# A change to a kernel

A Trainium2 kernel in Tile for eight cores. Each change is traced through the code before it is run; then its result is given, and at the end why.

## The inputs

From the reference program:

~~~python
kernel_name = 'mk_adj_resnorm_d4_adj_r2_9e31ba'
~~~

The reference program's inputs, by name, type and shape, before any split over the cores:

~~~text
x: bfloat16 [4096, 64]
adj: bfloat16 [4096, 4096]
L0_gnn_W: bfloat16 [64, 64]
L0_gnn_b: bfloat16 [64]
L1_gnn_W: bfloat16 [64, 64]
L1_gnn_att_self: bfloat16 [8, 8]
L1_gnn_att_neigh: bfloat16 [8, 8]
L1_gnn_bias: bfloat16 [8, 8]
L2_gnn_weight: bfloat16 [4, 64, 64]
~~~

## The kernel

This version passes the check below.

~~~python
from concourse import mybir, bass
BF = mybir.dt.bfloat16
F32 = mybir.dt.float32
AF = mybir.ActivationFunctionType
ALU = mybir.AluOpType
AX = mybir.AxisListType
ET = mybir.EngineType
CORES = [list(range(8))]
POOL0 = {0: 2, 1: 1, 2: 1, 5: 3, 9: 4, 13: 3, 17: 1}
ACT4 = (5, 7, 9, 11)
EVACS = {2 * k + 1: (3 + (k + 1) // 2, (k + 1) % 2) for k in range(9)}
DMA_JT = [jt for jt in range(3, 32) if jt % 4 != 1 and jt != 27 or jt == 29]
FILL_AHEAD, ADD_AHEAD = 7, 4
EARLY = {jt: 1 for jt in DMA_JT if jt < 8}
BIG = 1.0e30
N_SAFE, S_SAFE = 30.0, 60.0
def input_shard_spec():
    return {"x": (("core_a", "core_b", "hbm"), None)}
def plan_units():
    plan = []
    for jt in range(32):
        n_act = 4 if jt in ACT4 else 3
        plan.append((n_act, POOL0.get(jt, 0), 4 - n_act if jt < 30 else 0))
    return plan
def kernel(tc, ins, outs):
    nc = tc.nc
    x, adj, out = ins["x"], ins["adj"], outs[0]
    V, S, G, T, SP = nc.vector, nc.scalar, nc.gpsimd, nc.tensor, nc.sync
    with tc.sbuf_pool(name="big", bufs=1) as big, tc.sbuf_pool(name="small", bufs=1) as sm, \
         tc.psum_pool(name="pa", bufs=1) as psa, tc.psum_pool(name="pb", bufs=5) as psb, \
         tc.manual_schedule(engines={ET.PE, ET.DVE, ET.Activation, ET.Pool, ET.SP}):
        wf_cm = tc.sbuf_pool(name="wf", bufs=1)
        wfp = wf_cm.__enter__()
        acp_cm = tc.sbuf_pool(name="acp", bufs=1)
        acp = acp_cm.__enter__()
        S.preload_act_table_set("natural_log_exp_and_others")
        a_n = [big.tile([128, 4, 512], BF, name=f"a_n{R}") for R in range(8)]
        at = [big.tile([128, 4, 512], BF, name=f"at{R}") for R in range(8)]
        ac = [acp.tile([128, 4, 512], BF, name=f"ac{R}") for R in range(8)]
        pid = SP.partition_id()
        adjc = adj[:, bass.ds(pid * 512, 512)].rearrange("(r t p) j -> p r t j", p=128, t=4)
        adjr = adj[bass.ds(pid * 512, 512), :].rearrange("(t p) j -> p t j", t=4)
        xb0 = sm.tile([128, 4, 64], BF, name="xb0")
        S.dma_start(out=xb0[:], in_=x[:, :].rearrange("(t p) f -> p t f", t=4))
        w0 = sm.tile([64, 64], BF, name="w0")
        S.dma_start(out=w0[:], in_=ins["L0_gnn_W"][:, :])
        w1 = sm.tile([64, 80], BF, name="w1")
        for R in range(8):
            SP.dma_start(out=ac[R][:], in_=adjc[:, R, :, :])
        for R in range(2):
            SP.dma_start(out=a_n[R][:], in_=adjr[:, :, R * 512:(R + 1) * 512])
        asn = sm.tile([64, 2], BF, name="asn")
        G.dma_start(out=asn[:, 0:1], in_=ins["L1_gnn_att_self"][:, :].rearrange("h d -> (h d)").unsqueeze(1))
        G.dma_start(out=asn[:, 1:2], in_=ins["L1_gnn_att_neigh"][:, :].rearrange("h d -> (h d)").unsqueeze(1))
        b0 = sm.tile([128, 64], BF, name="b0")
        G.dma_start(out=b0[:], in_=ins["L0_gnn_b"][:].unsqueeze(0).to_broadcast((128, 64)))
        G.dma_start(out=w1[:, 0:64], in_=ins["L1_gnn_W"][:, :])
        b1 = sm.tile([1, 64], BF, name="b1")
        G.dma_start(out=b1[:], in_=ins["L1_gnn_bias"][:, :].rearrange("h d -> (h d)").unsqueeze(0))
        w2 = sm.tile([64, 4, 64], BF, name="w2")
        G.dma_start(out=w2[:], in_=ins["L2_gnn_weight"][:, :, :].rearrange("k i o -> i k o"))
        ident = sm.tile([128, 128], BF, name="ident")
        V.memset(ident[:], 1.0)
        hm = sm.tile([64, 8], F32, name="hm")
        V.memset(hm[:], 1.0)
        G.affine_select(out=ident[:], in_=ident[:], pattern=[[-1, 128]], compare_op=ALU.is_equal, fill=0.0, base=0, channel_multiplier=1)
        G.affine_select(out=hm[:], in_=hm[:], pattern=[[-8, 8]], compare_op=ALU.is_ge, fill=0.0, base=0, channel_multiplier=1)
        G.affine_select(out=hm[:], in_=hm[:], pattern=[[8, 8]], compare_op=ALU.is_ge, fill=0.0, base=7, channel_multiplier=-1)
        eps = sm.tile([128, 1], F32, name="eps")
        V.memset(eps[:], 1e-5)
        eps_x = sm.tile([128, 1], F32, name="eps_x")
        V.memset(eps_x[:], 1e-5 / 0.81)
        nbig = sm.tile([128, 1], F32, name="nbig")
        V.memset(nbig[:], -BIG)
        ones = sm.tile([128, 128], BF, name="ones")
        V.memset(ones[:], 1.0)
        zeros = sm.tile([128, 512], BF, name="zeros")
        V.memset(zeros[:], 0.0)
        sel = sm.tile([128, 4, 9], BF, name="sel")
        V.tensor_copy(out=sel[:], in_=ident[:].rearrange("p (q e) -> p q e", q=4)[:, :, 0:9])
        xwf = sm.tile([128, 4, 64], F32, name="xwf")
        xg = [[sm.tile([128, 8, 64], BF, name=f"xg{i}{q}") for q in range(4)] for i in range(3)]
        xo = sm.tile([128, 8, 4, 64], BF, name="xo")
        gth = sm.tile([128, 8, 4, 8], BF, name="gth")
        gv = sm.tile([128, 8, 4, 145], BF, name="gv")
        def half(tl, hf):
            return tl[:, 2 * hf:2 * hf + 2, :]
        pools = [sm]
        def small(name, shape, dt=F32):
            return pools[-1].tile(shape, dt, name=name)
        def warm(n, cols=512):
            pw = psb.tile([128, 512], F32, name="pt")
            for _ in range(n):
                T.matmul(pw[:, 0:cols], lhsT=ident[:], rhs=zeros[:, 0:cols], start=True, stop=True)
        def ln_stats(xin, st, mv):
            for t in range(4):
                V.bn_stats(out=st[:, t, :], in_=xin[:, t, :])
            for t in range(4):
                V.bn_aggr(out=mv[:, t, :], in_=st[:, t, :])
        def ln_rstd(mv, rs):
            S.activation(out=rs[:], in_=mv[:, :, 1], func=AF.Ln, bias=eps[:])
            S.activation(out=rs[:], in_=rs[:], func=AF.Exp, scale=-0.5)
        def ln_apply(xin, mean, rs, o, hf):
            for t in (2 * hf, 2 * hf + 1):
                V.tensor_scalar(out=o[:, t, :], in0=xin[:, t, :], scalar1=mean(t), scalar2=rs[:, t:t + 1], op0=ALU.subtract, op1=ALU.mult)
        shared = [gth[:], gv[:], xo[:]] + [g[:] for four in xg for g in four]
        first_cm = tc.collective(replica_groups=CORES, shared_outs=[gth[:], gv[:], xo[:]] + [g[:] for g in xg[0]], sems=7)
        cc = first_cm.__enter__()
        sems = list(cc.sems)
        if True:
            def ag(o, i, pattern=None):
                s = sems.pop()
                inc = cc.remote_dma_broadcast_einops(o, i, remote_sem=s, repeat=pattern or ("R P T F -> S P R T F" if len(i.shape) == 3 else "R P F -> S P R F"), sizes={"t": 4} if pattern else None)
                cc.wait_inc(s, inc, acquire=[o])
            pxt = psa.tile([64, 512], BF, name="b0")
            for t in range(4):
                T.transpose(pxt[:, t * 128:(t + 1) * 128], xb0[:, t, :], ident[:])
            xt0 = small("xt0", [64, 512], BF)
            V.tensor_copy(out=xt0[:], in_=pxt[:])
            pxw = psa.tile([128, 4, 64], F32, name="b1")
            for t in range(4):
                T.matmul(pxw[:, t, :], lhsT=xt0[:, t * 128:(t + 1) * 128], rhs=w0[:], start=True, stop=True)
            V.tensor_copy(out=xwf[:], in_=pxw[:])
            asel = small("asel", [64, 16], BF)
            V.tensor_tensor(out=asel[:, 0:8], in0=hm[:], in1=asn[:, 0:1].to_broadcast((64, 8)), op=ALU.mult)
            V.tensor_tensor(out=asel[:, 8:16], in0=hm[:], in1=asn[:, 1:2].to_broadcast((64, 8)), op=ALU.mult)
            b1x = small("b1x", [1, 4, 80], BF)
            V.memset(b1x[:], 0.0)
            V.tensor_copy(out=b1x[:, :, 0:64], in_=b1[:].unsqueeze(1).to_broadcast((1, 4, 64)))
            prow = psb.tile([128, 512], F32, name="pt")
            for R in range(5):
                for u in range(4):
                    T.matmul(prow[:], lhsT=ones[:], rhs=ac[R][:, u, :], start=R == 0 and u == 0, stop=R == 4 and u == 3)
            rows = [small(f"row{k}", [1, 512], BF) for k in range(2)]
            V.tensor_copy(out=rows[0][:], in_=prow[0:1, :])
            V.tensor_tensor(out=rows[1][:], in0=prow[0:1, :], in1=rows[0][:], op=ALU.subtract)
            pdeg = psa.tile([128, 4], F32, name="b2")
            T.matmul(pdeg[:], lhsT=ident[:], rhs=zeros[:, 0:4], start=True, stop=False, skip_group_check=True)
            warm(2)
            def deg_part(R):
                for u in range(4):
                    for t in range(4):
                        T.matmul(pdeg[:, t:t + 1], lhsT=ac[R][:, u, t * 128:(t + 1) * 128], rhs=ones[:, 0:1], start=False, stop=R == 7 and u == 3, skip_group_check=True)
            deg_part(5)
            warm(4)
            deg_part(6)
            for row in rows:
                for t in range(4):
                    T.matmul(pdeg[:, t:t + 1], lhsT=row[:, t * 128:(t + 1) * 128], rhs=ones[0:1, 0:1], start=False, stop=False, skip_group_check=True)
            warm(3)
            deg_part(7)
            warm(3)
            deg = small("deg", [128, 4])
            msk = small("msk", [128, 4])
            dinv = small("dinv", [128, 4])
            zb = small("zb", [128, 4, 64], BF)
            V.tensor_scalar(out=deg[:], in0=pdeg[:], scalar1=1.0, scalar2=1e-18, op0=ALU.add, op1=ALU.max)
            V.tensor_scalar(out=msk[:], in0=pdeg[:], scalar1=-1.0, scalar2=None, op0=ALU.is_gt)
            S.activation(out=deg[:], in_=deg[:], func=AF.Ln)
            S.activation(out=deg[:], in_=deg[:], func=AF.Exp, scale=-0.5)
            V.tensor_tensor(out=xwf[:], in0=xwf[:], in1=msk[:].unsqueeze(2).to_broadcast((128, 4, 64)), op=ALU.mult)
            for hf in range(2):
                V.tensor_tensor(out=half(zb, hf), in0=half(xwf, hf), in1=deg[:, 2 * hf:2 * hf + 2].unsqueeze(2).to_broadcast((128, 2, 64)), op=ALU.mult)
                for t in (2 * hf, 2 * hf + 1):
                    ag(xg[0][t][:], zb[:, t, :])
            V.tensor_tensor(out=dinv[:], in0=deg[:], in1=msk[:], op=ALU.mult)
            V.tensor_copy(out=a_n[2][:, 0, 0:1], in_=zb[:, 2, 0:1])
            for R in range(2, 8):
                SP.dma_start(out=a_n[R][:], in_=adjr[:, :, R * 512:(R + 1) * 512])
            def transposes(R, engs):
                for h2 in range(2):
                    pt = psb.tile([128, 2, 512], BF, name="pt")
                    for u in range(2):
                        for t in range(4):
                            T.transpose(pt[:, u, t * 128:(t + 1) * 128], a_n[R][:, t, (2 * h2 + u) * 128:(2 * h2 + u + 1) * 128], ident[:])
                    if engs[h2] == "v":
                        V.tensor_copy(out=at[R][:, 2 * h2:2 * h2 + 2, :], in_=pt[:])
                    else:
                        S.copy(out=at[R][:, 2 * h2:2 * h2 + 2, :], in_=pt[:])
            pcs = psa.tile([64, 256], F32, name="b1")
            T.matmul(pcs[:], lhsT=ones[0:64, 0:64], rhs=w2[:].rearrange("p k o -> p (k o)"), start=True, stop=True)
            pwt = psa.tile([64, 64], BF, name="b0")
            T.transpose(pwt[:], w1[:, 0:64], ident[0:64, 0:64])
            wt, wc = small("wt", [64, 64], BF), small("wc", [64, 256], BF)
            V.tensor_copy(out=wt[:], in_=pwt[:])
            V.scalar_tensor_tensor(out=wc[:], in0=pcs[:], scalar=-1.0 / 64, in1=w2[:].rearrange("p k o -> p (k o)"), op0=ALU.mult, op1=ALU.add)
            transposes(0, "va")
            pwa = psb.tile([64, 16], F32, name="pt")
            T.matmul(pwa[:], lhsT=wt[:], rhs=asel[:], start=True, stop=True)
            V.tensor_copy(out=w1[:, 64:80], in_=pwa[:])
            wrep = small("wrep", [64, 8, 128], BF)
            V.tensor_copy(out=wrep[:], in_=w1[:, 64:72].unsqueeze(2).to_broadcast((64, 8, 128)))
            warm(1)
            wtiles = {}
            def new_fill(jt):
                wtiles[jt, 0] = wfp.tile([128, 4, 512], BF, name="wf", bufs=9)
                return wtiles[jt, 0]
            def minus_big(eng, jt, w, q):
                if eng is V:
                    V.tensor_scalar(out=w[:, q, :], in0=at[jt // 4][:, jt % 4, :], scalar1=1.0, scalar2=BIG, op0=ALU.subtract, op1=ALU.mult)
                else:
                    S.activation(out=w[:, q, :], in_=at[jt // 4][:, jt % 4, :], func=AF.Identity, scale=BIG, bias=nbig[:])
            fills = [(jt, q) for jt in EARLY for q in range(EARLY[jt], 4)]
            def act_fills(lo, hi):
                for jt in EARLY:
                    if lo <= jt < hi:
                        w = new_fill(jt)
                        for q in range(EARLY[jt]):
                            minus_big(S, jt, w, q)
            def dve_fills(n):
                for jt, q in fills[:n]:
                    minus_big(V, jt, wtiles[jt, 0], q)
                del fills[:n]
            act_fills(0, 4)
            dve_fills(3)
            psum0 = [psa.tile([128, 64], F32, name=f"b{t}") for t in range(3)] + [psb.tile([128, 64], F32, name="pt")]
            for t in range(4):
                T.matmul(psum0[t][:], lhsT=ident[:], rhs=zb[:, t, :], start=True, stop=False)
            def spmm_order(n_first):
                return [(q, t) for q in range(n_first) for t in range(4)] + [(q, t) for t in range(4) for q in range(n_first, 4)]
            for k, (q, t) in enumerate(spmm_order(2)):
                for R in range(8):
                    T.matmul(psum0[t][:], lhsT=ac[R][:, q, t * 128:(t + 1) * 128], rhs=xg[0][q][:, R, :], start=False, stop=q == 3 and R == 7)
                if k == 3:
                    transposes(1, "va")
                    act_fills(4, 8)
                    dve_fills(6)
            acp_cm.__exit__(None, None, None)
            h0 = small("h0", [128, 4, 64])
            x1b = small("x1b", [128, 4, 64], BF)
            x1f = small("x1f", [128, 4, 64])
            st0, mv0, rs0 = small("st0", [128, 4, 6]), small("mv0", [128, 4, 2]), small("rs0", [128, 4])
            def tr_half(R, h2, eng):
                pt = psb.tile([128, 2, 512], BF, name="pt")
                for u in range(2):
                    for t in range(4):
                        T.transpose(pt[:, u, t * 128:(t + 1) * 128], a_n[R][:, t, (2 * h2 + u) * 128:(2 * h2 + u + 1) * 128], ident[:])
                (V.tensor_copy if eng == "v" else S.copy)(out=at[R][:, 2 * h2:2 * h2 + 2, :], in_=pt[:])
            for hf in range(2):
                pair = (2 * hf, 2 * hf + 1)
                for t in pair:
                    V.scalar_tensor_tensor(out=h0[:, t, :], in0=psum0[t][:], scalar=dinv[:, t:t + 1], in1=b0[:], op0=ALU.mult, op1=ALU.add)
                for t in pair:
                    V.scalar_tensor_tensor(out=h0[:, t, :], in0=h0[:, t, :], scalar=0.0, in1=xb0[:, t, :], op0=ALU.max, op1=ALU.add)
                for t in pair:
                    V.bn_stats(out=st0[:, t, :], in_=h0[:, t, :])
                for t in pair:
                    V.bn_aggr(out=mv0[:, t, :], in_=st0[:, t, :])
                ts = slice(2 * hf, 2 * hf + 2)
                S.activation(out=rs0[:, ts], in_=mv0[:, ts, 1], func=AF.Ln, bias=eps[:])
                S.activation(out=rs0[:, ts], in_=rs0[:, ts], func=AF.Exp, scale=-0.5)
                tr_half(2, hf, "a")
                if hf:
                    tr_half(3, 0, "a")
            acc = [psa.tile([128, 512], F32, name=("b0", "b1")[g]) for g in range(2)]
            for g in range(2):
                T.matmul(acc[g][:], lhsT=ident[:], rhs=zeros[:], start=True, stop=False, skip_group_check=True)
            po = psa.tile([128, 4, 72], F32, name="b2")
            T.matmul(po[:].rearrange("p t f -> p (t f)"), lhsT=ident[:], rhs=zeros[:, 0:288], start=True, stop=False, skip_group_check=True)
            pxt1 = psb.tile([64, 512], BF, name="pt")
            xt1 = small("xt1", [64, 512], BF)
            pf = psb.tile([128, 4, 80], F32, name="pt")
            T.matmul(pf[:].rearrange("p t f -> p (t f)"), lhsT=ones[0:1, :], rhs=b1x[:].rearrange("p t f -> p (t f)"), start=True, stop=False, skip_group_check=True)
            for hf in range(2):
                ln_apply(h0, lambda t: mv0[:, t, 0:1], rs0, x1b, hf)
                dve_fills(2 if hf == 0 else 1)
                for t in (2 * hf, 2 * hf + 1):
                    T.transpose(pxt1[:, t * 128:(t + 1) * 128], x1b[:, t, :], ident[:])
            for hf in range(2):
                V.tensor_copy(out=xt1[:, 256 * hf:256 * hf + 256], in_=pxt1[:, 256 * hf:256 * hf + 256])
                for t in (2 * hf, 2 * hf + 1):
                    T.matmul(pf[:, t, :], lhsT=xt1[:, t * 128:(t + 1) * 128], rhs=w1[:], start=False, stop=True, skip_group_check=True)
            beta, rr, thf = small("beta", [128, 4, 8]), small("rr", [128, 4, 8]), small("thf", [128, 4, 8])
            payt = small("payt", [128, 4, 8], BF)
            payv = small("payv", [128, 4, 145], BF)
            S.activation(out=thf[:], in_=pf[:, :, 72:80], func=AF.Exp, scale=-0.8)
            S.activation(out=beta[:], in_=pf[:, :, 72:80], func=AF.Exp)
            S.activation(out=rr[:], in_=pf[:, :, 64:72], func=AF.Exp, scale=0.8)
            big_n, flag = small("big_n", [128, 4, 16]), small("flag", [1, 1], mybir.dt.int32)
            flag_p = small("flag_p", [128, 1], BF)
            S.activation(out=big_n[:, :, 0:8], in_=pf[:, :, 64:72], func=AF.Square, scale=N_SAFE / S_SAFE)
            S.activation(out=big_n[:, :, 8:16], in_=pf[:, :, 72:80], func=AF.Square)
            V.tensor_scalar(out=payt[:], in0=thf[:], scalar1=-1.0, scalar2=None, op0=ALU.mult)
            ag(gth[:], payt[:])
            diag = small("diag", [128, 4, 4, 128], BF)
            def make_diag(k):
                if k >= 2:
                    G.tensor_tensor(out=diag[:, :, k, :], in0=ident[:].unsqueeze(1).to_broadcast((128, 4, 128)), in1=rr[:, :, 4 + k:5 + k].to_broadcast((128, 4, 128)), op=ALU.mult)
                    return
                for t in range(4):
                    V.tensor_scalar(out=diag[:, t, k, :], in0=ident[:], scalar1=rr[:, t, 4 + k:5 + k], scalar2=None, op0=ALU.mult)
            rb = [sm.tile([128, (4, 1)[g], 512], BF, name=f"rb{g}") for g in range(2)]
            def rb_pe(g, q):
                pr = psb.tile([128, 512], F32, name="pt")
                T.matmul(pr[:], lhsT=wrep[:, 4 * g + q, :], rhs=xt1[:], start=True, stop=True)
                S.activation(out=rb[g][:, q, :], in_=pr[:], func=AF.Exp, scale=0.8)
            for q in range(4):
                rb_pe(0, q)
            rb_pe(1, 0)
            payV = payv[:, :, 0:72].rearrange("p t (h e) -> p t h e", e=9)
            payD = payv[:, :, 72:144].rearrange("p t (h e) -> p t h e", e=9)
            fv = pf[:, :, 0:64].rearrange("p t (h d) -> p t h d", d=8)
            V.tensor_tensor(out=payV[:, :, :, 0:8], in0=fv, in1=beta[:].unsqueeze(3).to_broadcast((128, 4, 8, 8)), op=ALU.mult)
            V.tensor_copy(out=payV[:, :, :, 8], in_=beta[:])
            V.tensor_reduce(out=payv[:, :, 144], in_=big_n[:], axis=AX.X, op=ALU.max)
            V.tensor_tensor(out=payD, in0=payV, in1=thf[:].unsqueeze(3).to_broadcast((128, 4, 8, 9)), op=ALU.mult)
            make_diag(2)
            ag(gv[:], payv[:])
            make_diag(3)
            make_diag(1)
            wk_cm = tc.sbuf_pool(name="work", bufs=1)
            wk = wk_cm.__enter__()
            gthv = gth[:].rearrange("p r t h -> p (r t) h")
            def dve_ts(jt, g, qs):
                w = wtiles[jt, g]
                for q in qs:
                    src = w if g == 0 and jt in DMA_JT else rb[g]
                    V.tensor_scalar(out=w[:, q, :], in0=src[:, q, :], scalar1=gthv[:, jt, 4 * g + q:4 * g + q + 1], scalar2=0.0, op0=ALU.add, op1=ALU.max)
            def mask(jt, g, npool, n):
                w = wtiles[jt, g]
                a = at[jt // 4][:, jt % 4, :].unsqueeze(1)
                if npool:
                    G.tensor_tensor(out=w[:, 0:npool, :], in0=w[:, 0:npool, :], in1=a.to_broadcast((128, npool, 512)), op=ALU.mult)
                if n > npool:
                    V.tensor_tensor(out=w[:, npool:n, :], in0=w[:, npool:n, :], in1=a.to_broadcast((128, n - npool, 512)), op=ALU.mult)
            def act_unit(jt, k):
                pd = psb.tile([128, 512], F32, name="pt")
                for t in range(4):
                    T.matmul(pd[:, t * 128:(t + 1) * 128], lhsT=a_n[jt // 4][:, t, jt % 4 * 128:(jt % 4 + 1) * 128], rhs=diag[:, t, k, :], start=True, stop=True)
                S.activation(out=wtiles[jt, 1][:, k, :], in_=pd[:], func=AF.Relu, bias=gthv[:, jt, 4 + k:5 + k])
            def final(jt, g):
                w = wtiles[jt, g]
                for q in range(4):
                    h = 4 * g + q
                    T.matmul(acc[g][32 * q:32 * q + 9, :], lhsT=gv[:, jt // 4, jt % 4, 9 * h:9 * h + 9], rhs=w[:, q, :], start=False, stop=False, skip_group_check=True, tile_position=(0, 32 * q))
            def delta(jt):
                for t in range(4):
                    T.matmul(po[:, t, :], lhsT=at[jt // 4][:, jt % 4, t * 128:(t + 1) * 128], rhs=gv[:, jt // 4, jt % 4, 72:144], start=False, stop=False, skip_group_check=True)
            def fill(jt):
                w = new_fill(jt)
                minus_big(V, jt, w, 0)
                SP.dma_start(out=w[:, 1:4, :], in_=w[:, 0:1, :].to_broadcast((128, 3, 512)))
            def add(jt):
                G.dma_start(out=wtiles[jt, 0][:], in_=rb[0][:], accum_op=ALU.add)
            def exact_attention():
                with tc.sbuf_pool(name="exact", bufs=1) as ex:
                    xr, xh = ex.tile([128, 4, 64], BF, name="xr"), ex.tile([64, 512], BF, name="xh")
                    xat = ex.tile([64, 8, 512], BF, name="xat")
                    fj, nj = ex.tile([128, 8, 4, 8, 9], BF, name="fj"), ex.tile([128, 8, 4, 8], F32, name="nj")
                    own, num = ex.tile([128, 4, 8], F32, name="own"), ex.tile([128, 4, 8, 9], F32, name="num")
                    V.memset(fj[:], 1.0)
                    def project(lhs):
                        pn = psb.tile([128, 4, 80], F32, name="pt")
                        T.matmul(pn[:].rearrange("p t f -> p (t f)"), lhsT=ones[0:1, :], rhs=b1x[:].rearrange("p t f -> p (t f)"), start=True, stop=False, skip_group_check=True)
                        for t in range(4):
                            T.matmul(pn[:, t, :], lhsT=lhs[:, t * 128:(t + 1) * 128], rhs=w1[:], start=False, stop=True, skip_group_check=True)
                        return pn
                    V.tensor_copy(out=own[:], in_=project(xt1)[:, :, 64:72])
                    with tc.For_i(0, 8) as R:
                        V.tensor_copy(out=xr[:], in_=xo[:, bass.ds(R, 1), :, :].rearrange("p r t f -> p (r t) f"))
                        px = psb.tile([64, 512], BF, name="pt")
                        for t in range(4):
                            T.transpose(px[:, t * 128:(t + 1) * 128], xr[:, t, :], ident[:])
                        V.tensor_copy(out=xh[:], in_=px[:])
                        V.tensor_copy(out=xat[:, bass.ds(R, 1), :].rearrange("p r i -> p (r i)"), in_=xh[:])
                        pn = project(xh)
                        for t in range(4):
                            V.tensor_copy(out=fj[:, bass.ds(R, 1), t, :, 0:8].rearrange("p r h d -> p (r h) d"), in_=pn[:, t, 0:64].rearrange("p (h d) -> p h d", d=8))
                        V.tensor_copy(out=nj[:, bass.ds(R, 1), :, :].rearrange("p r t h -> p (r t) h"), in_=pn[:, :, 72:80])
                    wn, ws = ex.tile([64, 128], BF, name="wn"), ex.tile([64, 128], BF, name="ws")
                    fh, nh = ex.tile([128, 8, 4, 9], BF, name="fh"), ex.tile([128, 8, 4], F32, name="nh")
                    mx, m, dm = ex.tile([128, 8, 4], F32, name="mx"), ex.tile([128, 4], F32, name="m"), ex.tile([128, 4, 128], BF, name="dm")
                    srep, mrep = ex.tile([128, 512], F32, name="srep"), ex.tile([128, 512], F32, name="mrep")
                    neg, val = ex.tile([128, 4, 512], F32, name="neg"), ex.tile([128, 4, 512], F32, name="val")
                    wx, ah = ex.tile([128, 4, 512], BF, name="wx"), ex.tile([9, 512], BF, name="ah")
                    with tc.For_i(0, 8) as h:
                        hd = bass.ds(h, 1)
                        V.tensor_copy(out=ws[:], in_=wrep[:, hd, :].rearrange("p h e -> p (h e)"))
                        V.tensor_copy(out=wn[:], in_=w1[:, bass.ds(h + 72, 1)].to_broadcast((64, 128)))
                        V.tensor_copy(out=fh[:], in_=fj[:, :, :, hd, :].rearrange("p r t h e -> p r t (h e)"))
                        V.tensor_copy(out=nh[:], in_=nj[:, :, :, hd].rearrange("p r t h -> p r (t h)"))
                        for R in range(8):
                            pr = psb.tile([128, 512], F32, name="pt")
                            T.matmul(pr[:], lhsT=wn[:], rhs=xat[:, R, :], start=True, stop=True)
                            V.tensor_scalar(out=neg[:], in0=a_n[R][:], scalar1=1.0, scalar2=1.0e10, op0=ALU.subtract, op1=ALU.mult)
                            V.tensor_tensor(out=val[:], in0=neg[:], in1=pr[:].unsqueeze(1).to_broadcast((128, 4, 512)), op=ALU.add)
                            V.tensor_reduce(out=mx[:, R, :], in_=val[:], axis=AX.X, op=ALU.max)
                        V.tensor_reduce(out=m[:], in_=mx[:].rearrange("p r t -> p t r"), axis=AX.X, op=ALU.max)
                        V.tensor_tensor(out=m[:], in0=m[:], in1=own[:, :, hd].rearrange("p t h -> p (t h)"), op=ALU.add)
                        V.scalar_tensor_tensor(out=m[:], in0=m[:], scalar=0.2, in1=m[:], op0=ALU.mult, op1=ALU.max)
                        V.tensor_tensor(out=dm[:], in0=ident[:].unsqueeze(1).to_broadcast((128, 4, 128)), in1=m[:].unsqueeze(2).to_broadcast((128, 4, 128)), op=ALU.mult)
                        ps = psb.tile([128, 512], F32, name="pt")
                        T.matmul(ps[:], lhsT=ws[:], rhs=xt1[:], start=True, stop=True)
                        S.copy(out=srep[:], in_=ps[:])
                        pm = psb.tile([128, 512], F32, name="pt")
                        T.matmul(pm[:], lhsT=ones[:], rhs=dm[:].rearrange("p t e -> p (t e)"), start=True, stop=True)
                        S.copy(out=mrep[:], in_=pm[:])
                        ph = psb.tile([9, 512], F32, name="pt")
                        for R in range(8):
                            V.tensor_scalar(out=neg[:], in0=at[R][:], scalar1=1.0, scalar2=1.0e10, op0=ALU.subtract, op1=ALU.mult)
                            V.tensor_tensor(out=val[:], in0=srep[:].unsqueeze(1).to_broadcast((128, 4, 512)), in1=nh[:, R, :].unsqueeze(2).to_broadcast((128, 4, 512)), op=ALU.add)
                            V.scalar_tensor_tensor(out=val[:], in0=val[:], scalar=0.2, in1=val[:], op0=ALU.mult, op1=ALU.max)
                            V.tensor_tensor(out=val[:], in0=val[:], in1=mrep[:].unsqueeze(1).to_broadcast((128, 4, 512)), op=ALU.subtract)
                            V.tensor_tensor(out=val[:], in0=val[:], in1=neg[:], op=ALU.add)
                            S.activation(out=wx[:], in_=val[:], func=AF.Exp)
                            for u in range(4):
                                T.matmul(ph[:], lhsT=fh[:, R, u, :], rhs=wx[:, u, :], start=R == 0 and u == 0, stop=R == 7 and u == 3)
                        S.copy(out=ah[:], in_=ph[:])
                        pq = psb.tile([128, 4, 9], F32, name="pt")
                        for t in range(4):
                            T.matmul(pq[:, t, :], lhsT=ah[:, t * 128:(t + 1) * 128], rhs=ident[0:9, 0:9], start=True, stop=True)
                        V.tensor_copy(out=num[:, :, hd, :].rearrange("p t h e -> p t (h e)"), in_=pq[:])
                    V.tensor_copy(out=po[:], in_=num[:].rearrange("p t h e -> p t (h e)"))
            plan = plan_units()
            todo, ready, deltas = [], [], list(range(32))
            for jt in range(FILL_AHEAD):
                if jt in DMA_JT and jt not in EARLY:
                    fill(jt)
            for jt in range(ADD_AHEAD):
                if jt in DMA_JT:
                    add(jt)
            for jt in range(32):
                n_act, p0, p1 = plan[jt]
                if jt == 24:
                    unsafe = nc.values_load(flag[0:1, 0:1], engines=[ET.PE, ET.DVE, ET.Activation, ET.Pool, ET.SP], min_val=0, max_val=1)
                if jt + ADD_AHEAD in DMA_JT:
                    add(jt + ADD_AHEAD)
                ev = None
                if jt in EVACS:
                    R, h2 = EVACS[jt]
                    ev = psb.tile([128, 2, 512], BF, name="pt")
                    for u in range(2):
                        for t in range(4):
                            T.transpose(ev[:, u, t * 128:(t + 1) * 128], a_n[R][:, t, (2 * h2 + u) * 128:(2 * h2 + u + 1) * 128], ident[:])
                for g in range(2):
                    if (jt, g) not in wtiles:
                        wtiles[jt, g] = wk.tile([128, 4, 512], BF, name=f"w{g}", bufs=4 + 2 * g)
                for k in range(4 - n_act, 4):
                    act_unit(jt, k)
                dma = jt in DMA_JT
                new = [] if dma else [(jt, 0, p0, 4)]
                if jt + FILL_AHEAD in DMA_JT and jt + FILL_AHEAD not in EARLY:
                    fill(jt + FILL_AHEAD)
                if ev is not None:
                    V.tensor_copy(out=at[R][:, 2 * h2:2 * h2 + 2, :], in_=ev[:])
                dve_ts(jt, 0, range(4))
                if jt == 1:
                    make_diag(0)
                if jt == 14:
                    V.tensor_reduce(out=flag_p[:], in_=gv[:, :, :, 144], axis=AX.XY, op=ALU.max)
                    V.tensor_scalar(out=flag_p[:], in0=flag_p[:], scalar1=N_SAFE * N_SAFE, scalar2=None, op0=ALU.is_gt)
                if jt == 16:
                    pfl = psb.tile([1, 1], F32, name="pt")
                    T.matmul(pfl[:], lhsT=flag_p[:], rhs=ones[:, 0:1], start=True, stop=True)
                    V.tensor_scalar(out=flag[:], in0=pfl[:], scalar1=0.0, scalar2=None, op0=ALU.is_gt)
                if dma:
                    ready.append((jt, 0))
                if n_act < 4:
                    dve_ts(jt, 1, range(4 - n_act))
                    new.append((jt, 1, p1, 4 - n_act))
                else:
                    ready.append((jt, 1))
                for args in todo:
                    mask(*args)
                    ready.append(args[:2])
                todo = new
                if jt % 2 == 1:
                    while ready and ready[0][0] <= jt - (3 if jt < 31 else 2):
                        final(*ready.pop(0))
                    while jt > 2 and deltas and deltas[0] <= (jt - 1 if jt < 27 else jt + 2):
                        delta(deltas.pop(0))
            ag(xo[:], x1b[:])
            for t in range(4):
                G.tensor_scalar(out=x1f[:, t, :], in0=h0[:, t, :], scalar1=mv0[:, t, 0:1], scalar2=rs0[:, t:t + 1], op0=ALU.subtract, op1=ALU.mult)
            for args in todo:
                mask(*args)
                ready.append(args[:2])
            for d in deltas:
                delta(d)
            for args in ready:
                final(*args)
            wk_cm.__exit__(None, None, None)
            wf_cm.__exit__(None, None, None)
            tail_cm = tc.sbuf_pool(name="tail", bufs=1)
            pools.append(tail_cm.__enter__())
            first_cm.__exit__(None, None, None)
            second_cm = tc.collective(replica_groups=CORES, shared_outs=[g[:] for four in xg for g in four], sems=12)
            cc = second_cm.__enter__()
            sems = list(cc.sems)
            accs = [[small(f"accs{g}{hf}", [128, 256], BF) for hf in range(2)] for g in range(2)]
            h1 = small("h1", [128, 4, 64])
            x2f, x2b = small("x2f", [128, 4, 64]), small("x2b", [128, 4, 64], BF)
            st1, mv1, rs1 = small("st1", [128, 4, 6]), small("mv1", [128, 4, 2]), small("rs1", [128, 4])
            rden = small("rden", [128, 4, 8])
            for hf in range(2):
                V.tensor_copy(out=accs[0][hf][:], in_=acc[0][:, 256 * hf:256 * hf + 256])
            for hf in range(2):
                S.copy(out=accs[1][hf][:], in_=acc[1][:, 256 * hf:256 * hf + 256])
            for hf in range(2):
                for t in range(2):
                    for g in range(2):
                        T.matmul(po[:, 2 * hf + t, 36 * g:36 * g + 36], lhsT=accs[g][hf][:, t * 128:(t + 1) * 128], rhs=sel[:].rearrange("p q e -> p (q e)"), start=False, stop=True, skip_group_check=True)
            with tc.If(unsafe > 0):
                exact_attention()
            warm(4)
            def rstd_half(mv, rs, hf):
                ts = slice(2 * hf, 2 * hf + 2)
                S.activation(out=rs[:, ts], in_=mv[:, ts, 1], func=AF.Ln, bias=eps[:])
                S.activation(out=rs[:, ts], in_=rs[:, ts], func=AF.Exp, scale=-0.5)
            def aggr_half(st, mv, hf):
                for t in (2 * hf, 2 * hf + 1):
                    V.bn_aggr(out=mv[:, t, :], in_=st[:, t, :])
            def ln_send(xin, mv, rs, o, g, hf):
                for t in (2 * hf, 2 * hf + 1):
                    V.tensor_scalar(out=o[:, t, :], in0=xin[:, t, :], scalar1=mv[:, t, 0:1], scalar2=rs[:, t:t + 1], op0=ALU.subtract, op1=ALU.mult)
                    ag(g[t][:], o[:, t, :])
            for k in range(3):
                for hf in range(2):
                    ts = slice(2 * hf, 2 * hf + 2)
                    pov = po[:, ts, :].rearrange("p t (h e) -> p t h e", e=9)
                    if k == 0:
                        V.reciprocal(out=rden[:, ts, :], in_=pov[:, :, :, 8])
                    elif k == 1:
                        V.tensor_tensor(out=half(h1, hf).rearrange("p t (h d) -> p t h d", d=8), in0=pov[:, :, :, 0:8], in1=rden[:, ts, :].unsqueeze(3).to_broadcast((128, 2, 8, 8)), op=ALU.mult)
                    else:
                        V.scalar_tensor_tensor(out=half(h1, hf), in0=half(h1, hf), scalar=0.0, in1=half(x1f, hf), op0=ALU.max, op1=ALU.add)
            h1b, h1t = small("h1b", [128, 4, 64], BF), [small(f"h1t{hf}", [64, 256], BF) for hf in range(2)]
            ph = [psb.tile([64, 256], BF, name="pt") for hf in range(2)]
            pw = [psa.tile([128, 2, 192], F32, name=f"b{hf}") for hf in range(2)]
            pw3 = [psb.tile([128, 2, 64], F32, name="pt"), psa.tile([128, 2, 64], F32, name="b2")]
            for hf in range(2):
                S.copy(out=half(h1b, hf), in_=half(h1, hf))
                for t in range(2):
                    T.transpose(ph[hf][:, 128 * t:128 * t + 128], h1b[:, 2 * hf + t, :], ident[:])
            bb = [small(f"bb{k}", [128, 4, 64], BF) for k in range(3)]
            def weigh(o, hf, c0):
                for t in range(2):
                    T.matmul(o[hf][:, t, :], lhsT=h1t[hf][:, 128 * t:128 * t + 128], rhs=wc[:, c0:c0 + o[hf].shape[2]], start=True, stop=True, skip_group_check=True)
            def send_b3(t):
                V.tensor_scalar(out=bb[0][:, t, :], in0=pw3[t // 2][:, t % 2, :], scalar1=rs1[:, t:t + 1], scalar2=None, op0=ALU.mult)
                ag(xg[1][t][:], bb[0][:, t, :])
            def stats1(hf):
                for t in (2 * hf, 2 * hf + 1):
                    V.bn_stats(out=st1[:, t, :], in_=h1[:, t, :])
            warm(1, 256)
            stats1(0)
            aggr_half(st1, mv1, 0)
            rstd_half(mv1, rs1, 0)
            V.tensor_copy(out=h1t[0][:], in_=ph[0][:])
            weigh(pw3, 0, 192)
            warm(2)
            stats1(1)
            aggr_half(st1, mv1, 1)
            rstd_half(mv1, rs1, 1)
            send_b3(0)
            V.tensor_copy(out=h1t[1][:], in_=ph[1][:])
            weigh(pw3, 1, 192)
            for t in range(1, 4):
                send_b3(t)
            for hf in range(2):
                weigh(pw, hf, 0)
            warm(2)
            def spmm(src, n_first):
                pa = [psb.tile([128, 64], F32, name="pt") for t in range(4)]
                for q, t in spmm_order(n_first):
                    for R in range(8):
                        T.matmul(pa[t][:], lhsT=at[R][:, q, t * 128:(t + 1) * 128], rhs=src[q][:, R, :], start=q == 0 and R == 0, stop=q == 3 and R == 7)
                return pa
            x1_seen = small("x1_seen", [128, 1], BF)
            V.tensor_copy(out=x1_seen[:], in_=xo[:, 7, 3, 63:64])
            xw2, c1, base = small("xw2", [128, 4, 64]), small("c1", [128, 4, 64]), small("base", [128, 4, 64])
            for t in range(4):
                V.tensor_scalar(out=xw2[:, t, :], in0=pw[t // 2][:, t % 2, 128:192], scalar1=rs1[:, t:t + 1], scalar2=None, op0=ALU.mult)
            for t in range(4):
                V.scalar_tensor_tensor(out=c1[:, t, :], in0=pw[t // 2][:, t % 2, 64:128], scalar=rs1[:, t:t + 1], in1=bb[0][:, t, :], op0=ALU.mult, op1=ALU.subtract)
            for hf in range(2):
                ln_apply(h1, lambda t: mv1[:, t, 0:1], rs1, x2f, hf)
            pa = spmm(xg[1], 1)
            for t in range(4):
                V.scalar_tensor_tensor(out=bb[1][:, t, :], in0=pa[t][:], scalar=2.0, in1=xw2[:, t, :], op0=ALU.mult, op1=ALU.add)
                ag(xg[2][t][:], bb[1][:, t, :])
            for t in range(4):
                V.scalar_tensor_tensor(out=base[:, t, :], in0=pw[t // 2][:, t % 2, 0:64], scalar=rs1[:, t:t + 1], in1=x2f[:, t, :], op0=ALU.mult, op1=ALU.add)
            pa = spmm(xg[2], 1)
            V.tensor_tensor(out=base[:], in0=base[:], in1=bb[1][:], op=ALU.subtract)
            for t in range(4):
                V.scalar_tensor_tensor(out=bb[2][:, t, :], in0=pa[t][:], scalar=2.0, in1=c1[:, t, :], op0=ALU.mult, op1=ALU.add)
                ag(xg[0][t][:], bb[2][:, t, :])
            pa = spmm(xg[0], 1)
            warm(2)
            second_cm.__exit__(None, None, None)
            third_cm = tc.collective(replica_groups=CORES, shared_outs=[xo[:]] + [g[:] for g in xg[1]], sems=8)
            cc = third_cm.__enter__()
            sems = list(cc.sems)
            h2, x3f, x3b = small("h2", [128, 4, 64]), small("x3f", [128, 4, 64]), small("x3b", [128, 4, 64], BF)
            st2, mv2, rs2 = small("st2", [128, 4, 6]), small("mv2", [128, 4, 2]), small("rs2", [128, 4])
            def ln2(eng, o, t):
                eng.tensor_scalar(out=o[:, t, :], in0=h2[:, t, :], scalar1=mv2[:, t, 0:1], scalar2=rs2[:, t:t + 1], op0=ALU.subtract, op1=ALU.mult)
            for t in range(5):
                if t < 4:
                    V.tensor_tensor(out=h2[:, t, :], in0=pa[t][:], in1=base[:, t, :], op=ALU.add)
                    V.bn_stats(out=st2[:, t, :], in_=h2[:, t, :])
                    V.bn_aggr(out=mv2[:, t, :], in_=st2[:, t, :])
                    S.activation(out=rs2[:, t:t + 1], in_=mv2[:, t, 1:2], func=AF.Ln, bias=eps[:])
                    S.activation(out=rs2[:, t:t + 1], in_=rs2[:, t:t + 1], func=AF.Exp, scale=-0.5)
                if t:
                    ln2(V, x3b, t - 1)
                    ag(xg[1][t - 1][:], x3b[:, t - 1, :])
                    ln2(G, x3f, t - 1)
            st3, mv3, gain = small("st3", [128, 4, 6]), small("mv3", [128, 4, 2]), small("gain", [128, 4])
            mean = small("mean", [128, 4])
            ln_stats(x3f, st3, mv3)
            S.activation(out=gain[:], in_=mv3[:, :, 1], func=AF.Ln, bias=eps_x[:])
            S.activation(out=gain[:], in_=gain[:], func=AF.Exp, scale=-0.5)
            V.tensor_scalar(out=mean[:], in0=mv3[:, :, 0], scalar1=1.0 / 0.9, scalar2=None, op0=ALU.add)
            pa = spmm(xg[1], 2)
            pr = small("pr", [128, 4, 64])
            outer, cen, shift = small("outer", [128, 4]), small("cen", [128, 4]), small("shift", [128, 4])
            ob = small("ob", [128, 4, 64], BF)
            def last(step, t):
                c = slice(t, t + 1)
                if step == 0:
                    V.tensor_tensor_reduce(out=pr[:, t, :], in0=pa[t][:], in1=x3f[:, t, :], scale=-0.01 / 0.9, scalar=0.0, op0=ALU.mult, op1=ALU.add, accum_out=outer[:, c])
                elif step == 1:
                    V.tensor_tensor(out=cen[:, c], in0=outer[:, c], in1=mean[:, c], op=ALU.add)
                elif step == 2:
                    V.scalar_tensor_tensor(out=shift[:, c], in0=outer[:, c], scalar=1.0 / 0.9, in1=cen[:, c], op0=ALU.add, op1=ALU.subtract)
                else:
                    V.tensor_scalar(out=ob[:, t, :], in0=x3f[:, t, :], scalar1=shift[:, c], scalar2=gain[:, c], op0=ALU.add, op1=ALU.mult)
                    ag(xo[32 * t:32 * t + 32, :, :, :], ob[:, t, :], "R (p t) f -> S p R t f")
            for step, t in ((0, 0), (1, 0), (0, 1), (2, 0), (1, 1), (3, 0), (2, 1), (0, 2), (3, 1), (1, 2), (2, 2), (0, 3), (3, 2), (1, 3), (2, 3), (3, 3)):
                last(step, t)
        third_cm.__exit__(None, None, None)
        for ps in [slice(k, k + 32) for k in (0, 32, 64, 96)]:
            SP.dma_start(out=out[:, :].rearrange("(r p t) f -> p r (t f)", p=128, t=4)[ps], in_=xo[ps].rearrange("p r t f -> p r (t f)"))
        tail_cm.__exit__(None, None, None)
~~~

## The check

Each version is built for the chip and then run in the instruction-level simulator with its race detector on. The run must end, and the outputs must be finite and agree with the reference within bounds. A version can fail by a data race, a semaphore race, a deadlock, NaN or inf, wrong values, a read of memory that it has not written, or a refusal by the build. The simulator fills memory that was never written with NaN and refuses most reads of bytes that still belong to an earlier tile. Tile gives a tile its slot at its first write; tiles of one tag take their slots in the order in which the code first writes them, while other ready work may be reordered; a deadlock over slots is found when the kernel is built.

## Change 1, to the kernel above

~~~diff
--- before.py
+++ after.py
@@ -601,8 +601,7 @@
                     V.tensor_tensor(out=h2[:, t, :], in0=pa[t][:], in1=base[:, t, :], op=ALU.add)
                     V.bn_stats(out=st2[:, t, :], in_=h2[:, t, :])
                     V.bn_aggr(out=mv2[:, t, :], in_=st2[:, t, :])
-                    S.activation(out=rs2[:, t:t + 1], in_=mv2[:, t, 1:2], func=AF.Ln, bias=eps[:])
-                    S.activation(out=rs2[:, t:t + 1], in_=rs2[:, t:t + 1], func=AF.Exp, scale=-0.5)
+                    G.tensor_scalar(out=rs2[:, t:t + 1], in0=mv2[:, t, 1:2], scalar1=1e-5, scalar2=-0.5, op0=ALU.add, op1=ALU.pow)
                 if t:
                     ln2(V, x3b, t - 1)
                     ag(xg[1][t - 1][:], x3b[:, t - 1, :])
~~~

### Trace

1. The diff has one hunk, inside `for t in range(5)` of the third collective. Two ScalarE activations (Ln with `bias=eps[:]`, then Exp with `scale=-0.5`) that produced `rs2[:, t:t + 1]` are replaced by one GpSimd `tensor_scalar` with `op0=ALU.add` of 1e-5 and `op1=ALU.pow` of -0.5. It reads `mv2[:, t, 1:2]` and writes `rs2[:, t:t + 1]`. No tile, tag, pool, semaphore or PSUM bank is added.

2. Operand shapes and memory. `mv2` comes from `small("mv2", [128, 4, 2])`, F32; `mv2[:, t, 1:2]` is [128, 1]. `rs2` is [128, 4] F32 and `rs2[:, t:t + 1]` is [128, 1]. Both come from `pools[-1]`, which is the tail pool, an SBUF pool. GpSimd cannot touch PSUM, and neither operand is in PSUM. Both scalars are immediates. Element alignment is 4 bytes for each, so the addresses are legal.

3. Is `tensor_scalar` itself accepted on GpSimd? `ln2(G, x3f, t - 1)` already issues `eng.tensor_scalar` on G with two pointer scalars, and the x1f loop does likewise with `op0=ALU.subtract, op1=ALU.mult`. The instruction is therefore available there. `ALU.pow` on that engine is a new element. The Trainium skill does not say which ALU ops GpSimd accepts; its engine page describes the cores as programmable and elementwise work as slow rather than forbidden. No printed line refuses pow, and none uses it elsewhere, so this stays a residual doubt over the build.

4. Values. The old pair gives exp(-0.5 * ln(var + 1e-5)), since `V.memset(eps[:], 1e-5)`. The new form gives (var + 1e-5) ** -0.5. These are the same function. Variance from `bn_aggr` is not negative, so the base is at least about 1e-5 and the result at most about 316; no NaN or inf follows. With the order op0 then op1, add comes before pow, as in `op0=ALU.subtract, op1=ALU.mult` used for the layer norm. Accuracy should be no worse than two table evaluations.

5. Ordering by trips. At t = 0, V writes h2, st2 and mv2 for column 0, then G reads `mv2[:, 0, 1:2]` and writes `rs2[:, 0:1]`; there is no send. At t = 1, V does column 1, G computes `rs2[:, 1:2]`, then `ln2(V, x3b, 0)` reads `rs2[:, 0:1]` on V, `ag` sends, and `ln2(G, x3f, 0)` reads `rs2[:, 0:1]` on G. At t = 4, only `ln2(V, x3b, 3)`, the send and `ln2(G, x3f, 3)` remain. Each reader comes after its writer in the code, and Tile derives the cross-engine semaphores from tile accesses.

6. Could G to G through `rs2` be stale? Program order does not order the eight Q7 cores against one another. Each core owns 16 partitions, and `rs2` is written and read with the same partitions 0 to 127, so every core reads its own bytes. Tile also tracks the read-after-write dependence. That suspicion closes by Tile's tracked dependence.

7. Does `manual_schedule` make the G position a deadlock risk? The list includes `ET.Pool`, so the G queue follows code order: rstd 0, rstd 1, ln2 0, rstd 2, ln2 1, rstd 3, ln2 2, ln2 3. rstd t waits on V's `bn_aggr` of t. V's `ln2(V, x3b, t - 1)` waits on rstd t-1, which G reaches before anything that depends on that V instruction. At t = 1 V's bn work for column 1 is already queued ahead of `ln2(V, x3b, 0)`, so G's rstd 1 is satisfied without that later V instruction. No cycle forms.

8. What of sends by `ag`? Its issuing engine is hidden inside `remote_dma_broadcast_einops`. If it is G, the send of t-1 waits for `x3b` on V, which waits for rs2 t-1, earlier on G. The order still runs forward.

9. Removed instructions on ScalarE. The next S work is `gain` from `mv3`, which depends on `ln_stats(x3f, ...)` on V and hence on G's `ln2`. No wait that other code leaned on goes away, since those waits came from `rs2` and `mv2` alone. The Ln and Exp set stays loaded and in use; `eps` still has other readers.

10. Weighing. Dependencies, values and shapes all hold. The riskiest new access is G writing `rs2[:, t:t + 1]` ahead of `ln2(V, x3b, t - 1)`, closed by Tile's tracked dependence. The only open point is whether pow on GpSimd builds. The forecast is a pass, with a build refusal as the chief alternative.

Verdict before the run: it passes the check (chance of passing: 82 in 100).

### Result

The version was refused by the build.

~~~text
AssertionError: tensor_scalar on nc.gpsimd: op0=add and op1=pow must each be one of bypass, add, subtract, mult, max, min, is_equal, is_gt, is_ge, is_le, is_lt, the Pool engine's TENSOR_SCALAR op set (neuron-cc: NCC_IXCG966 "Instruction engine check failed (Pool)"; a bit-vector op pair is a Vector-engine-only form there, NCC_IBIR766). not_equal and the bit-vector ops run on nc.vector.tensor_scalar; divide, pow, mod and abs_max on neither engine's tensor_scalar
~~~

## Why change 1 failed

Another version passed the same check. Against the failing version:

~~~diff
--- before.py
+++ after.py
@@ -502,11 +502,11 @@
                         T.matmul(po[:, 2 * hf + t, 36 * g:36 * g + 36], lhsT=accs[g][hf][:, t * 128:(t + 1) * 128], rhs=sel[:].rearrange("p q e -> p (q e)"), start=False, stop=True, skip_group_check=True)
             with tc.If(unsafe > 0):
                 exact_attention()
+            S.preload_act_table_set("abs_reciprocal_sqrt_and_small")
             warm(4)
             def rstd_half(mv, rs, hf):
                 ts = slice(2 * hf, 2 * hf + 2)
-                S.activation(out=rs[:, ts], in_=mv[:, ts, 1], func=AF.Ln, bias=eps[:])
-                S.activation(out=rs[:, ts], in_=rs[:, ts], func=AF.Exp, scale=-0.5)
+                S.activation(out=rs[:, ts], in_=mv[:, ts, 1], func=AF.Abs_reciprocal_sqrt, bias=eps[:])
             def aggr_half(st, mv, hf):
                 for t in (2 * hf, 2 * hf + 1):
                     V.bn_aggr(out=mv[:, t, :], in_=st[:, t, :])
@@ -601,7 +601,7 @@
                     V.tensor_tensor(out=h2[:, t, :], in0=pa[t][:], in1=base[:, t, :], op=ALU.add)
                     V.bn_stats(out=st2[:, t, :], in_=h2[:, t, :])
                     V.bn_aggr(out=mv2[:, t, :], in_=st2[:, t, :])
-                    G.tensor_scalar(out=rs2[:, t:t + 1], in0=mv2[:, t, 1:2], scalar1=1e-5, scalar2=-0.5, op0=ALU.add, op1=ALU.pow)
+                    S.activation(out=rs2[:, t:t + 1], in_=mv2[:, t, 1:2], func=AF.Abs_reciprocal_sqrt, bias=eps[:])
                 if t:
                     ln2(V, x3b, t - 1)
                     ag(xg[1][t - 1][:], x3b[:, t - 1, :])
@@ -609,8 +609,7 @@
             st3, mv3, gain = small("st3", [128, 4, 6]), small("mv3", [128, 4, 2]), small("gain", [128, 4])
             mean = small("mean", [128, 4])
             ln_stats(x3f, st3, mv3)
-            S.activation(out=gain[:], in_=mv3[:, :, 1], func=AF.Ln, bias=eps_x[:])
-            S.activation(out=gain[:], in_=gain[:], func=AF.Exp, scale=-0.5)
+            S.activation(out=gain[:], in_=mv3[:, :, 1], func=AF.Abs_reciprocal_sqrt, bias=eps_x[:])
             V.tensor_scalar(out=mean[:], in0=mv3[:, :, 0], scalar1=1.0 / 0.9, scalar2=None, op0=ALU.add)
             pa = spmm(xg[1], 2)
             pr = small("pr", [128, 4, 64])
~~~

The fault is one argument, `op1`, of one line: `G.tensor_scalar(out=rs2[:, t:t + 1], in0=mv2[:, t, 1:2], scalar1=1e-5, scalar2=-0.5, op0=ALU.add, op1=ALU.pow)`. The rule comes from the message: each of op0 and op1 of a `tensor_scalar` on `nc.gpsimd` must be in a closed set of eleven, from bypass to is_lt. `ALU.add` is in it, `ALU.pow` is not. The builder asserts when the instruction is made, so the first trip, t = 0, already stops the build. Shapes, memory and order play no part.

The other G calls of this form stay inside the set: `ln2(G, x3f, t - 1)` and the x1f loop use `ALU.subtract` and `ALU.mult`.

The message adds that pow is on neither engine's `tensor_scalar`, so the same call on V would not be allowed either.

Hunk 2 of the passing version removes the line and computes the value on ScalarE with `func=AF.Abs_reciprocal_sqrt, bias=eps[:]`. That cures the fault: no pow is issued. Hunk 1 preloads a table set named for that function and moves `rstd_half` to it, and hunk 3 moves `gain` to it as well; these do not bear on the refusal.

On a chip. The build refuses this version, so no program exists and nothing reaches a chip.

The trace in hindsight. Step 3 met the deciding place and passed over it. It took `ln2(G, x3f, t - 1)` as evidence that `tensor_scalar` is available on G, then treated `ALU.pow` as a "residual doubt" because the GpSimd page calls the cores programmable. That describes what loadable code can do, not which ops this instruction accepts. The printed code gave a hint: every G `tensor_scalar` uses subtract and mult, and every inverse root of a variance goes through Ln and Exp on S, with `ALU.pow` nowhere. That is a warning, not proof; the op set itself stands only in the message.

Step 10 named a build refusal as the chief alternative, yet the verdict gave 82 for a pass. Step 10 also called the write to `rs2` the riskiest access, when the op code was. Step 4's claim that accuracy is no worse assumed that pow runs at all. The ordering in steps 5 to 8 was not run.

To carry over. When a change gives `tensor_scalar` an ALU op that the kernel uses nowhere else, check that op against the engine's own op set, separately from whether the engine has the instruction. By the message, pow is in neither the Pool nor the Vector set.
